# A change to a kernel

A Trainium2 kernel in raw Bass. Each change is traced through the code before it is run; then its result is given, and at the end why.

## The inputs

From the reference program:

~~~python
kernel_name = 'mk_conv_attn_hybrid_d4_conv_nchw512_r4_acbb0f'
~~~

The reference program's inputs, by name, type and shape:

~~~text
x: float32 [16, 128, 16, 16]
L0_conv_conv_w: float32 [32, 128, 1, 1]
L0_conv_conv_b: float32 [32]
L0_conv_conv_k_w: float32 [1, 2, 1, 1]
L0_conv_conv_k_b: float32 [1]
L0_conv_conv_k2_w: float32 [1, 2, 1, 1]
L0_conv_conv_k2_b: float32 [1]
L0_conv_conv_kernel_w: float32 [25, 1, 1, 1]
L0_conv_conv_kernel_b: float32 [25]
L0_conv_conv_kernel2_w: float32 [9, 1, 1, 1]
L0_conv_conv_kernel2_b: float32 [9]
L0_conv_adap_bias: float32 [32]
L0_conv_atrous_bias: float32 [32]
L0_conv_fuse_w: float32 [128, 64, 1, 1]
L0_conv_fuse_b: float32 [128]
L2_attn_Wq: float32 [128, 128]
L2_attn_bq: float32 [128]
L2_attn_Wk: float32 [128, 128]
L2_attn_bk: float32 [128]
L2_attn_Wv: float32 [128, 128]
L2_attn_bv: float32 [128]
L2_attn_Wo: float32 [128, 128]
L2_attn_bo: float32 [128]
L2_ffn_router_w: float32 [8, 128]
L2_ffn_w_gate: float32 [8, 128, 256]
L2_ffn_w_up: float32 [8, 128, 256]
L2_ffn_w_down: float32 [8, 256, 128]
L3_attn_Wq: float32 [128, 128]
L3_attn_Wkv: float32 [256, 128]
L3_ffn_Wg: float32 [128, 8]
L3_ffn_W: float32 [8, 128, 512]
L3_ffn_V: float32 [8, 128, 512]
L3_ffn_W2: float32 [8, 512, 128]
~~~

## The kernel

This version passes the check below. Parts that the changes do not touch are left out, as marked.

~~~python
from contextlib import ExitStack
import concourse.bass as bass
from concourse import mybir
F32 = mybir.dt.float32
F32R = mybir.dt.float32r
U32 = mybir.dt.uint32
I32 = mybir.dt.int32
ALU = mybir.AluOpType
ACT = mybir.ActivationFunctionType
AX_X = mybir.AxisListType.X
P = 128
N, C, H, W = 16, 128, 16, 16
PIX = H * W
TOK = N * PIX
TILES = TOK // P
# ... lines 16 to 20 left out
FR, FC = 21, 20
# ... lines 22 to 29 left out
    def __init__(self, eng, sem, base=0):
        self.eng, self.sem, self.n = eng, sem, base
# ... lines 32 to 39 left out
    def sb(self, name, shape, dt=F32):
        return self.ctx.enter_context(self.nc.sbuf_tensor(name, shape, dt))
    def sem(self, name):
        s = self.ctx.enter_context(self.nc.semaphore(name))
        Kit.used.append(s)
        return s
class Step:
# ... lines 47 to 54 left out
    def round(self):
        return self.i + self.c // self.width
# ... lines 57 to 69 left out
    def step(at, known=None):
# ... lines 71 to 98 left out
def variances(nc, step, stats, tmp, out, count):
    step(nc.vector.tensor_tensor(tmp, stats[:, :, 1], stats[:, :, 4], ALU.subtract))
# ... lines 101 to 103 left out
def adaptive_conv(nc, top, x_dram, cw_dram, cb_dram, f1_dram, f2_dram, fuse_dram, ab_dram, fb_dram,
                  taps_dram, scal_dram):
    X, ps = top.X, top.ps
    with ExitStack() as ctx:
# ... lines 108 to 132 left out
        fcol = k.sb("fcol", [P, N, FR * FC])
        frow = k.sb("frow", [P, N, FR * FC])
        fcol_v = fcol[:].rearrange("p n (r c) -> p n r c", c=FC)
        frow_v = frow[:].rearrange("p n (r c) -> p n r c", c=FC)
# ... lines 137 to 139 left out
        consts_ready, pads_ready = k.sem("consts_ready"), k.sem("pads_ready")
# ... lines 141 to 145 left out
        wimg_half, lone_ready, gk_ready = k.sem("wimg_half"), k.sem("lone_rd"), k.sem("gk_rd")
# ... lines 147 to 150 left out
        @block.sync
        def _(sp):
            for i in range(4):
                sp.dma_start(X[:, i * (TOK // 4):(i + 1) * (TOK // 4)],
                             x_dram[:, i * (TOK // 4):(i + 1) * (TOK // 4)]).then_inc(x_in[i], 16)
            for dst, src in ((cw, cw_dram), (cb, cb_dram), (f1, f1_dram), (f2, f2_dram), (fuse, fuse_dram),
                             (ab, ab_dram), (fb, fb_dram)):
                sp.dma_start(dst[:], src).then_inc(w_in, 16)
            sp.dma_start(taps[:], taps_dram).then_inc(taps_in, 16)
            sp.dma_start(scal[:], scal_dram.partition_broadcast(P)).then_inc(taps_in, 16)
        @block.gpsimd
        def _(pool):
            step = Chain(pool, pool_chain)
            step(nc.gpsimd.memset(top.ident[:], 1.0))
            step(nc.gpsimd.affine_select(out=top.ident[:], in_=top.ident[:], compare_op=ALU.is_equal, fill=0.0,
                                         base=0, pattern=[[-1, P]], channel_multiplier=1))
            step(nc.gpsimd.memset(gavg[:], 1.0 / GN_GROUP))
            gv = gavg[:].rearrange("p (g r) -> p g r", r=GN_GROUP)
            step(nc.gpsimd.affine_select(out=gv, in_=gv, compare_op=ALU.is_ge, fill=0.0, base=0,
                                         pattern=[[-GN_GROUP, P // GN_GROUP], [0, GN_GROUP]], channel_multiplier=1))
# ... lines 171 to 178 stand in the diff
            act.wait_ge(std_ready, 1)
            nc.scalar.activation(top.rstd[:], VAR, ACT.Sqrt, bias=top.eps5[:]).then_inc(std_ready, 1)
            act.wait_ge(shift_ready, 1)
            def normed(pair):
                for a in range(2):
                    n = 2 * pair + a
                    last = nc.scalar.activation(xn[:, bass.ds(n * PIX, PIX)], X[:, bass.ds(n * PIX, PIX)], ACT.Identity,
                                                bias=shift[:, bass.ds(n, 1)], scale=top.rstd[:, bass.ds(n, 1)])
                last.then_inc(xn_ready, 1)
            def features(pair, b):
                act.wait_ge(feat_ps, pair + 1)
                src = ps[:, b, :].rearrange("p (n r c) -> p n r c", n=2, c=W)
                for q in range(QUADS):
                    rows = slice(q * CM, (q + 1) * CM)
                    for dst, r0, c0 in ((fcol_v, 3, 3 - q), (frow_v, 3 - q, 2)):
                        o = dst[rows, bass.ds(2 * pair, 2), r0:r0 + H, c0:c0 + W]
                        last = nc.scalar.activation(o, src[rows], ACT.Relu, bias=cb[rows])
                last.then_inc(feat_act, 1)
            def lone_taps(pair):
                for a in range(2):
                    n = 2 * pair + a
                    act.wait_ge(wimg_used, n + 1)
                    for t in LONE:
                        last = nc.scalar.activation(wimg[:, a, t, :], f1[:], ACT.Copy,
                                                    scale=gk[:, 0, bass.ds(n, 1), t])
                    last.then_inc(lone_ready, 1)
            for pair in range(2):
# ... lines 206 to 212 stand in the diff
                    normed(2 * i + b + 2)
                    lone_taps(2 * i + b)
            for b in range(2):
                features(N // 2 - 2 + b, b)
                lone_taps(N // 2 - 2 + b)
        @block.tensor
        def _(pe):
            pe.wait_ge(mean_ready, 1)
            pe.wait_ge(consts_ready, 1)
            nc.tensor.matmul(MEAN, gavg[:], mean_c[:], start=True, stop=True).then_inc(mean_ps, 1)
            pe.wait_ge(var_ready, 1)
            nc.tensor.matmul(VAR, gavg[:], sq[:], start=True, stop=True).then_inc(var_ps, 1)
            pe.wait_ge(w_in, 7 * 16)
            pe.wait_ge(pooled_ready, 1)
            nc.tensor.matmul(G, cw[:], pooled[:], start=True, stop=True).then_inc(g_ps, 1)
            pe.wait_ge(g_ready, 1)
            nc.tensor.matmul(BIAS, fuse[:], ab[:], start=True, stop=True).then_inc(bias_ps, 1)
            def features(pair, b):
                pe.wait_ge(xn_ready, pair + 1)
                nc.tensor.matmul(ps[:, b, :], cw[:], xn[:, bass.ds(pair * 2 * PIX, 2 * PIX)],
                                 start=True, stop=True).then_inc(feat_ps, 1)
            def convolve(pair, b):
                for a in range(2):
                    pe.wait_ge(wimg_ready, 2 * pair + a + 1)
                    pe.wait_ge(lone_ready, 2 * pair + a + 1)
                    for t in range(TAP_TILES):
                        src, r0, c0 = (fcol_v, 1 + t, 1) if t < KS else (frow_v, 1 + t - KS, KS - 1)
                        rhs = src[:, bass.ds(2 * pair + a, 1), r0:r0 + H, c0:c0 + W]
                        last = nc.tensor.matmul(ps[:, 2 + b, a * PIX:(a + 1) * PIX], wimg[:, a, t, :],
# ... lines 242 to 260 left out
        def _(dve):
# ... lines 262 to 273 left out
            for n in range(N):
                if n % 4 == 0:
                    dve.wait_ge(x_in[n // 4], 16)
                last = nc.vector.bn_stats(stats[:, n, :], X[:, n * PIX:(n + 1) * PIX])
# ... lines 278 to 280 left out
            step(variances(nc, step, stats, dev[:], sq[:], PIX))
            dve.wait_ge(mean_ps, 1)
            step(nc.vector.tensor_copy(top.mean[:], MEAN))
            step(nc.vector.tensor_tensor(dev[:], mean_c[:], top.mean[:], ALU.subtract))
# ... lines 285 to 288 left out
            step(nc.vector.tensor_tensor(pooled[:], mean_c[:], top.mean[:], ALU.subtract))
# ... lines 290 to 297 left out
            for m in range(2):
# ... lines 299 to 308 left out
                nc.vector.scalar_tensor_tensor(gk[:, m, :, :], kimg[:], 0.0, each(counts[:, m, :]), ALU.max,
                                               ALU.mult).then_inc(gk_ready, 1)
                dve.wait_ge(gk_ready, m + 1)
# ... lines 312 to 324 left out
            def outputs(pair, b):
                dve.wait_ge(wimg_used, 2 * pair + 4)
                at = X[:, bass.ds(pair * 2 * PIX, 2 * PIX)]
                nc.vector.scalar_tensor_tensor(at, ps[:, 2 + b, :], cbias[:], at, ALU.add,
                                               ALU.add).then_inc(out_read, 1)
                dve.wait_ge(out_read, pair + 3)
                for a in range(2):
                    n = 2 * pair + a
                    nc.vector.bn_stats(top.gn_stats[:, bass.ds(n, 1), :].rearrange("p a s -> p (a s)"),
                                       X[:, bass.ds(n * PIX, PIX)])
            dve.sem_inc(wimg_used, 2)
            dve.sem_inc(out_read, 2)
            for a in range(2):
                stationary(0, a)
            with dve.Fori(0, N // 4 - 1) as i:
                for b in range(2):
                    for a in range(2):
                        stationary(2 * i + b + 1, a)
                    outputs(2 * i + b, b)
            for a in range(2):
# ... lines 345 to 351 stand in the diff
        k = Kit(nc, ctx)
        mean_c = k.sb("mean_c2", [P, N])
        dev = k.sb("dev2", [P, N])
        sq = k.sb("sq2", [P, N])
        shift = k.sb("shift", [P, N])
        pad = k.sb("pad", [P, 4, PH * PW])
        rows = k.sb("rows", [P, 4, PH * W])
        mid = k.sb("mid", [P, 4, PIX])
        gavg = top.gavg
        dve_chain = k.sem("dve_chain_b")
        mean_ready, mean_ps, var_ready, var_ps, std_ready, norm_ready = (
            k.sem(s) for s in ("b_mean_rd", "b_mean_ps", "b_var_rd", "b_var_ps", "b_std_rd", "b_norm_rd"))
        pad_ready, rows_half, rows_ready, mid_ready, tok_ps, tok_ready = (
            k.sem(s) for s in ("pad_rd", "rows_half", "rows_rd", "mid_rd", "tok_ps", "tok_rd"))
        MEAN, VAR = ps[:, 4, 0:N], ps[:, 4, N:2 * N]
        image = lambda n: X[:, bass.ds(n * PIX, PIX)]
        block = ctx.enter_context(nc.Block(no_gpsimd_drain=True))
        @block.sync
        def _(sp):
            load_next(sp)
        @block.scalar
        def _(act):
            act.wait_ge(var_ps, 1)
            nc.scalar.activation(top.rstd[:], VAR, ACT.Sqrt, bias=top.eps5[:]).then_inc(std_ready, 1)
            act.wait_ge(norm_ready, 1)
            act.sem_inc(tok_ready, 4)
            def normed(at, first, last):
                act.wait_ge(rows_ready, at.n + 1)
                inner = pad[:, at.b4, :].rearrange("p (r c) -> p r c", c=PW)[:, 1:1 + H, 1:1 + W]
                nc.scalar.activation(inner, image(at.n).rearrange("p (r c) -> p r c", c=W), ACT.Identity,
                                     bias=shift[:, bass.ds(at.n, 1)],
                                     scale=top.rstd[:, bass.ds(at.n, 1)]).then_inc(pad_ready, 1)
            def tokens(at, first, last):
                act.wait_ge(tok_ps, at.n + 5)
# ... lines 386 to 391 stand in the diff
            def middle(at, first, last):
                pool.wait_ge(rows_ready, at.n + 5)
                pool.wait_ge(tok_ps, at.n + 1)
# ... lines 395 to 400 stand in the diff
            nc.tensor.matmul(MEAN, gavg[:], mean_c[:], start=True, stop=True).then_inc(mean_ps, 1)
            pe.wait_ge(var_ready, 1)
            nc.tensor.matmul(VAR, gavg[:], sq[:], start=True, stop=True).then_inc(var_ps, 1)
            pe.sem_inc(tok_ps, 4)
            def transpose(at, first, last):
                pe.wait_ge(mid_ready, at.n + 1)
                pe.wait_ge(tok_ready, at.n + 1)
                for half in range(2):
                    o = ps[:, at.b4, half * P:(half + 1) * P]
                    row = half * P
                    nc.tensor.matmul(o, rows[:, at.b4, row:row + P], top.ident[:], start=True, stop=False)
                    nc.tensor.matmul(o, rows[:, at.b4, row + 2 * W:row + 2 * W + P], top.ident[:], start=False,
                                     stop=False)
                    ins = nc.tensor.matmul(o, mid[:, at.b4, row:row + P], top.ident[:], start=False, stop=True)
                ins.then_inc(tok_ps, 1)
            pipeline(pe, [(0, transpose)], N)
        @block.vector
        def _(dve):
            step = Chain(dve, dve_chain)
            stats = top.gn_stats
            channel_means(nc, step, stats, mean_c[:]).then_inc(mean_ready, 1)
            dve.wait_ge(mean_ready, 1)
            step(variances(nc, step, stats, dev[:], sq[:], PIX))
            dve.wait_ge(mean_ps, 1)
            step(nc.vector.tensor_copy(top.mean[:], MEAN))
            step(nc.vector.tensor_tensor(dev[:], mean_c[:], top.mean[:], ALU.subtract))
# ... lines 427 to 444 left out
def keep_warm(nc, top, products, bank, rhs=None):
# ... lines 446 to 461 left out
        nc.scalar.activation(top.ln_rstd[:], top.ln_rstd[:], ACT.Sqrt, bias=top.eps5[:]).then_inc(std_ready, 1)
    return on_vector, on_scalar
def wait_apart(eng, sem, value, passed):
    eng.wait_ge(sem, value)
    eng.sem_inc(passed, 1)
def image_loop(eng, body):
    body(0, 0, True, False)
    with eng.Fori(0, (N - 2) // 2) as i:
        for b in (1, 2):
            body(2 * i + b, b % 2, False, False)
    body(N - 1, (N - 1) % 2, False, True)
class AttentionWeights:
    def __init__(self, k):
        self.wq = k.sb("wq", [P, 2, P])
        self.wk = k.sb("wk", [P, 2, P])
        self.wv = k.sb("wv", [P, P])
        self.wo = k.sb("wo", [P, P])
        self.bq = k.sb("bq", [P, 2])
        self.bk = k.sb("bk", [P, 2])
# ... lines 481 to 486 stand in the diff
        for dst, src in ((self.wv, wv), (self.wo, wo), (self.bq, bq), (self.bk, bk), (self.bv, bv)):
            sp.dma_start(dst[:], src).then_inc(self.loaded, 16)
        for t in range(2):
            sp.dma_start(self.bo[:, t, :], bo.partition_broadcast(P)).then_inc(self.loaded, 16)
def softmax_attention(nc, top, weights):
    T, ps, ident = top.T, top.ps, top.ident
    NH, HD = 8, 16
    HG = 4
    SCALE = HD ** -0.5
# ... lines 496 to 502 stand in the diff
        lower = k.sb("lower", [P, 1])
        warm = k.sb("warm", [P, 1])
# ... lines 505 to 510 stand in the diff
        qa = k.sb("qa", [P, 2, 2, PIX], F32R)
        qb = k.sb("qb", [P, 2, 2, PIX], F32R)
        ka = k.sb("ka", [P, 2, 2, PIX], F32R)
        kl = k.sb("kl", [P, 2, PIX])
        kb = k.sb("kb", [P, 2, 2, PIX], F32R)
        negmax = k.sb("negmax", [P, 2, 2, P])
        vaug = k.sb("vaug", [P, 2, 2, NH, 32])
        prob = k.sb("prob", [P, NH, 2, PIX])
        heads_T = k.sb("heads_T", [P, 2, PIX])
        inv = k.sb("inv", [P, 2 * NH])
        heads = k.sb("heads", [P, 2, P])
        att = k.sb("att", [P, PIX])
        masks_ready, chain, chain2, zeros_ready, passed_pool, centred = (
            k.sem(f"c_{s}") for s in ("masks", "chain", "chain2", "zeros", "passed_pool", "centred"))
        xn_ready, xT_ps, xT_ready, q_ps, k_ps, v_ps = (
            k.sem(f"c_{s}") for s in ("xn_rd", "xT_ps", "xT_rd", "q_ps", "k_ps", "v_ps"))
        q_ready, k_ready, q_low_ready, qa_ready, ka_ready, kl_ready, kb_ready, v_ready = (
            k.sem(f"c_{s}") for s in ("q_rd", "k_rd", "q_low_rd", "qa_rd", "ka_rd", "kl_rd", "kb_rd", "v_rd"))
        max_ps, max_ready, maxT_ps, qb_ready, score_ps, prob_ready = (
# ... lines 530 to 533 left out
        Q = ps[:, 4, :].rearrange("p (g t) -> p g t", g=2)
        MAXT = Q
        K = ps[:, 5, :].rearrange("p (g t) -> p g t", g=2)
        PV = ps[:, 6, :].rearrange("p (g t) -> p g t", g=2)
        HEADS = ps[:, 6, :].rearrange("p (t g c) -> p t g c", t=2, g=2)
        ATT = ps[:, 6, 0:PIX]
        OUT = ps[:, 6, PIX:2 * PIX]
        XT = ps[:, 7, 0:PIX]
        V = ps[:, 7, PIX:2 * PIX]
# ... lines 543 to 552 left out
        def image_exists(known, ahead):
            return known is None or 0 <= known + ahead < N
# ... lines 555 to 557 left out
        def _(pool):
# ... lines 559 to 563 left out
            def splits(m, b, fresh=False):
# ... lines 565 to 571 left out
                nc.gpsimd.tensor_tensor(qa[:, b], q32[:, b], q_low[:], ALU.subtract).then_inc(qa_ready, 1)
# ... lines 573 to 577 left out
                nc.gpsimd.tensor_tensor(kl[:], k32[:, b], ka[:, b], ALU.subtract).then_inc(kl_ready, 1)
# ... lines 579 to 584 left out
            def normed(m, b):
                wait_apart(pool, xT_ps, m - 1, passed_pool)
                of_tile = lambda v: v[:, bass.ds(2 * m, 2)].unsqueeze(2).broadcast_to([P, 2, C])
                nc.gpsimd.tensor_tensor(xn[:, b], T[:, bass.ds(2 * m, 2), :], of_tile(top.ln_mean),
                                        ALU.subtract).then_inc(centred, 1)
                wait_apart(pool, centred, m - 1, passed_pool)
                nc.gpsimd.tensor_tensor(xn[:, b], xn[:, b], of_tile(top.ln_rstd), ALU.mult).then_inc(xn_ready, 1)
            splits(0, 0, True)
            splits(1, 1, True)
            normed(2, 0)
            def period(n, b, known):
                if image_exists(known, 3):
                    normed(n + 3, 1 - b)
                if image_exists(known, 2):
                    splits(n + 2, b)
            periods(pool, period)
        @block.scalar
        def _(act):
            norm_on_scalar(act)
            nc.scalar.activation(warm[:], top.eps5[:], ACT.Exp)
            act.wait_ge(w_in, 9 * 16)
            act.wait_ge(masks_ready, 1)
# ... lines 607 to 612 stand in the diff
                for g in range(2):
                    last = nc.scalar.activation(q32[:, b, g], Q[:, g], ACT.Identity, bias=bq[:, g:g + 1])
                last.then_inc(q_ready, 1)
            def keys(m, b):
                act.wait_ge(k_ps, m + 1)
                for g in range(2):
                    last = nc.scalar.activation(k32[:, b, g], K[:, g], ACT.Identity, bias=bk[:, g:g + 1])
                last.then_inc(k_ready, 1)
            def values(m, b, first=False):
                act.wait_ge(v_ps, m + 1)
                if not first:
                    act.wait_ge(pv_ps, 2 * m - 2)
                nc.scalar.activation(vaug[:, b, :, :, 1:1 + HD],
                                     V.rearrange("p (t h d) -> p t h d", t=2, d=HD), ACT.Copy).then_inc(v_ready, 1)
            def exps(n, h, known):
                act.wait_ge(score_ps, NH * n + h + 1)
                if known != 0:
                    act.wait_ge(pv_ps, 2 * n - 1 + h // HG)
                nc.scalar.activation(prob[:, h].rearrange("p t q -> p (t q)"), ps[:, h % 2, :], ACT.Exp,
                                     scale=SCALE).then_inc(prob_ready, 1)
            def unnormed(n):
                act.wait_ge(pv_ps, 2 * n + 2)
                nc.scalar.activation(heads_T[:], PV, ACT.Copy).then_inc(headsT_ready, 1)
# ... lines 636 to 645 left out
            def period(n, b, known):
# ... lines 647 to 650 left out
                if image_exists(known, 1):
                    values(n + 1, 1 - b, known == 0)
                exps(n, 2, known)
                exps(n, 3, known)
                if image_exists(known, 2):
                    transposed(n + 2, b)
                exps(n, 4, known)
                exps(n, 5, known)
                if image_exists(known, 2):
                    queries(n + 2, b)
                if known != 0:
                    attention(n - 1)
                exps(n, 6, known)
                exps(n, 7, known)
                if image_exists(known, 2):
                    keys(n + 2, b)
            periods(act, period)
            unnormed(N - 1)
            attention(N - 1)
        @block.tensor
        def _(pe):
            pe.wait_ge(w_in, 9 * 16)
            def transpose(m, b, first=False):
# ... lines 674 to 696 stand in the diff
                for t in range(2):
                    last = nc.tensor.matmul(V[:, t * P:(t + 1) * P], xT[:, b, t * P:(t + 1) * P], wv[:],
                                            start=True, stop=True)
                last.then_inc(v_ps, 1)
            def await_max_banks(m, h, first=False):
                if h == 0:
                    pe.wait_ge(qa_ready, m + 1)
                    pe.wait_ge(ka_ready, m + 1)
                if not first or h >= 2:
                    pe.wait_ge(max_ready, NH * m + h)
            def max_scores(m, b, h, t):
                g, rows = h // HG, slice(32 * (h % HG), 32 * (h % HG) + 32)
                ins = nc.tensor.matmul(ps[:, 2 + h % 2, t * PIX:(t + 1) * PIX],
                                       qa[rows, b, g, t * P:(t + 1) * P], ka[rows, b, g, :],
                                       start=True, stop=True)
                if t == 1:
                    ins.then_inc(max_ps, 1)
            def transpose_maxima(n, g):
                for t in range(2):
                    last = nc.tensor.transpose(MAXT[:, g, t * P:(t + 1) * P], negmax[:, t, g, :], ident[:])
                last.then_inc(maxT_ps, 1)
            def score(n, b, h, t, part):
                g, rows = h // HG, slice(32 * (h % HG), 32 * (h % HG) + 32)
                o = ps[:, h % 2, t * PIX:(t + 1) * PIX]
# ... lines 721 to 763 left out
            def output(n):
                pe.wait_ge(att_ready, n + 1)
                for t in range(2):
                    last = nc.tensor.matmul(OUT[:, t * C:(t + 1) * C], att[:, t * P:(t + 1) * P], wo[:],
# ... lines 768 to 788 left out
            def period(n, b, known):
                following = image_exists(known, 1)
# ... lines 791 to 800 left out
                if image_exists(known, 2):
# ... lines 802 to 808 left out
                if image_exists(known, 2):
# ... lines 810 to 819 left out
                if image_exists(known, 2):
# ... lines 821 to 828 left out
        def _(dve):
            step = Chain(dve, chain)
            nc.vector.memset(vaug[:, 0, :, :, 1:], 0.0)
            nc.vector.memset(vaug[:, 0, :, :, 0:1], 1.0).then_inc(zeros_ready, 1)
            nc.vector.memset(negmax[:], 0.0)
            rows = ident[:].rearrange("p (j r) -> p j r", r=32)
            XY = mybir.AxisListType.XY
            nc.vector.tensor_reduce(upper[:], rows[:, :, 0:HD], XY, ALU.add)
            nc.vector.tensor_reduce(lower[:], rows[:, :, HD:32], XY, ALU.add)
            nc.vector.tensor_reduce(one_row[:], rows[:, :, ROW_MAX:ROW_MAX + 1], XY, ALU.add).then_inc(masks_ready, 1)
            norm_on_vector(dve)
            dve.wait_ge(masks_ready, 1)
            def normed(m, b):
                for t in range(2):
                    last = nc.vector.tensor_scalar(
                        xn[:, b, t, :], T[:, 2 * m + t, :],
                        top.ln_mean[:, 2 * m + t:2 * m + t + 1], top.ln_rstd[:, 2 * m + t:2 * m + t + 1],
                        ALU.subtract, ALU.mult)
                last.then_inc(xn_ready, 1)
            def maxima(m, h):
                dve.wait_ge(max_ps, NH * m + h + 1)
                col = 32 * (h % HG) + ROW_MAX
# ... lines 851 to 856 stand in the diff
                                               ALU.add).then_inc(qb_ready, 1)
            def normalise(n):
                dve.wait_ge(heads_ps, n + 1)
                h = ps[:, 6, :].rearrange("p (h r) -> p h r", r=32)
                nc.vector.reciprocal(inv[:], h[:, :, 0]).then_inc(inv_ready, 1)
                dve.wait_ge(inv_ready, n + 1)
                nc.vector.tensor_tensor(heads[:].rearrange("p t (h d) -> p (t h) d", d=HD), h[:, :, 1:1 + HD],
                                        inv[:].unsqueeze(2).broadcast_to([P, 2 * NH, HD]),
                                        ALU.mult).then_inc(heads_ready, 1)
            def add_output(n):
                dve.wait_ge(out_ps, n + 1)
                dve.wait_ge(bo_added, n + 1)
                t = T[:, bass.ds(2 * n, 2), :].rearrange("p t c -> p (t c)")
                nc.vector.tensor_tensor(t, OUT, t, ALU.add).then_inc(tok_ready, 1)
            def statistics(n):
                dve.wait_ge(tok_ready, n + 1)
# ... lines 873 to 878 stand in the diff
            for h in (4, 5):
                maxima(0, h)
            def period(n, b, known):
                for h in (6, 7):
                    maxima(n, h)
                if image_exists(known, 1):
                    for h in (0, 1):
                        maxima(n + 1, h)
                queries_low(n, b, 1)
                if known != 0:
                    normalise(n - 1)
# ... lines 890 to 895 stand in the diff
                if known != 0:
                    add_output(n - 1)
                if image_exists(known, 1):
                    queries_low(n + 1, 1 - b, 0)
                if known != 0:
                    statistics(n - 1)
            periods(dve, period)
            normalise(N - 1)
            add_output(N - 1)
            statistics(N - 1)
def token_statistics(nc, top, n):
    for a in range(2):
        t = 2 * n + a
        last = nc.vector.bn_stats(top.ln_stats[:, bass.ds(t, 1), :].rearrange("p a s -> p (a s)"),
                                  top.T[:, bass.ds(t, 1), :].rearrange("p a c -> p (a c)"))
    return last
class Moe:
    E, TOP = 8, 2
    SLOT_TILES = (TOP * TOK + E * (P - 1)) // P
    def __init__(self, nc, k, hidden, tag):
# ... lines 916 to 934 left out
class WeightSplit:
    EVERY = 4
    def __init__(self, nc, k, moe, w_in_dram):
# ... lines 938 to 940 left out
        self.loaded = [k.sem(f"raw_in{b}") for b in range(2)]
        self.high_ready, self.low_ready = k.sem("w_high_rd"), k.sem("w_low_rd")
    def piece(self, w, j):
        return w[:, j // 2, (j % 2) * self.moe.F:(j % 2 + 1) * self.moe.F]
    def load(self, sp, j):
        if j >= 2:
            sp.wait_ge(self.low_ready, j - 1)
        sp.dma_start(self.raw[:, j % 2, :], self.piece(self.dram, j)).then_inc(self.loaded[j % 2], 16)
    def high(self, act):
        def body(at, first, last):
            j = at.n // self.EVERY
            if at.n % self.EVERY == 0 and j < self.pieces:
                act.wait_ge(self.loaded[j % 2], 16 * (j // 2 + 1))
                self.nc.scalar.activation(self.piece(self.moe.w_high, j), self.raw[:, j % 2, :],
                                          ACT.Copy).then_inc(self.high_ready, 1)
        return body
    def low(self, dve):
        def body(at, first, last):
            j = at.n // self.EVERY
            if at.n % self.EVERY == 2 and j < self.pieces:
                dve.wait_ge(self.high_ready, j + 1)
                self.nc.vector.tensor_tensor(self.piece(self.moe.w_low, j), self.raw[:, j % 2, :],
                                             self.piece(self.moe.w_high, j), ALU.subtract).then_inc(self.low_ready, 1)
        return body
def linear_attention(nc, top, wq_dram, wkv_dram, moe):
    T, ps, ident = top.T, top.ps, top.ident
# ... lines 967 to 969 left out
    with ExitStack() as ctx:
        k = Kit(nc, ctx)
        wq = k.sb("e_wq", [P, C])
# ... lines 973 to 975 left out
        xT = k.sb("e_xT", [P, 2, PIX])
        q_exp = k.sb("e_q_exp", [P, PIX])
        q_neg = k.sb("e_q_neg", [P, PIX])
        q = k.sb("e_q", [P, 2, PIX])
# ... lines 980 to 988 left out
        xn_ready, xT_ps, xT_ready, q_ps, kv_ps, q_parts, kv_parts, qf_ready, kf_ready = (
# ... lines 990 to 1005 left out
        XT = lambda b: ps[:, 4 * b, 0:PIX]
        Q = lambda b: ps[:, 4 * b, PIX:2 * PIX]
# ... lines 1008 to 1012 left out
        def _(sp):
            sp.dma_start(wq[:], wq_dram).then_inc(w_in, 16)
            sp.dma_start(wkv[:], wkv_dram).then_inc(w_in, 16)
# ... lines 1016 to 1049 left out
        def _(act):
# ... lines 1051 to 1054 left out
            def norm_factors(at, first, last):
# ... lines 1056 to 1060 left out
                for t in range(2):
                    ins = nc.scalar.activation(shift[:, at.b4, t:t + 1], neg_mean[:, at.b4, t:t + 1], ACT.Copy,
# ... lines 1063 to 1072 left out
            def transposed(at, first, last):
                act.wait_ge(xT_ps, at.n + 3)
                nc.scalar.activation(xT[:, at.b, :], XT(at.b), ACT.Copy).then_inc(xT_ready, 1)
            def parts(at, first, last):
                act.wait_ge(q_ps, at.n + 1)
                act.wait_ge(qf_ready, at.n + 2)
                nc.scalar.activation(q_neg[:], Q(at.b), ACT.Relu, scale=-1.0).then_inc(q_neg_ready, 1)
# ... lines 1080 to 1085 left out
                nc.scalar.activation(v[:, at.b, :, 0:C], KV(at.b)[:, :, 1, :], ACT.Copy)
# ... lines 1087 to 1090 left out
        def _(pe):
# ... lines 1092 to 1095 left out
            def transpose(at, first, last):
                pe.wait_ge(xn_ready, at.n + 1)
                pe.wait_ge(qf_ready, at.n + 1)
                for t in range(2):
                    ins = nc.tensor.transpose(XT(at.b)[:, t * P:(t + 1) * P], xn[:, at.b, t, :], ident[:])
                ins.then_inc(xT_ps, 1)
            def project(at, first, last):
                pe.wait_ge(xT_ready, at.n + 1)
                pe.wait_ge(kf_ready, at.n + 1)
                nc.tensor.matmul(Q(at.b), wq[:], xT[:, at.b, :], start=True, stop=True).then_inc(q_ps, 1)
                for t in range(2):
                    ins = nc.tensor.matmul(KV(at.b)[:, t].rearrange("p w c -> p (w c)"),
                                           xT[:, at.b, t * P:(t + 1) * P], wkv[:], start=True, stop=True)
# ... lines 1109 to 1124 left out
        def _(dve):
# ... lines 1126 to 1128 left out
            def moe_output(at, first, last):
                of_tile = lambda t: T[:, bass.ds(2 * at.n + t, 1), :].rearrange("p t c -> p (t c)")
                dve.wait_ge(ys_in[at.b4], 16 * 2 * moe.TOP * (at.round + 1))
# ... lines 1132 to 1150 left out
            def features(at, first, last):
                dve.wait_ge(q_parts, at.n + 3)
                dve.wait_ge(out_ps, at.n + 1)
                nc.vector.scalar_tensor_tensor(q[:, at.b, :], Q(at.b), 0.0, q_exp[:], ALU.max,
# ... lines 1155 to 1179 left out
def route(nc, top, moe, router_dram, w_in_dram, w_out_dram):
    T, ps, ident = top.T, top.ps, top.ident
    E, SLOT_TILES = moe.E, moe.SLOT_TILES
    TABLE = SLOT_TILES + SLOT_TILES % 2
    GROUP = 4
# ... lines 1185 to 1193 left out
    with ExitStack() as ctx:
        k = Kit(nc, ctx)
        sb = lambda name, shape, dt=F32: k.sb(f"{tag}_{name}", shape, dt)
        sem = lambda *names: [k.sem(f"{tag}_{s}") for s in names]
        router = sb("router", [P, E])
        xn = top.X[:].rearrange("p (t c) -> p t c", c=C)
        xT = sb("xT", [P, 2, GROUP * P])
        logits = sb("logits", [P, TILES, E])
        rest = sb("rest", [P, TILES, E])
        same = sb("same", [P, TILES, E])
        chosen = sb("chosen", [P, 2, TILES, E])
        both = sb("both", [P, TILES, E])
# ... lines 1206 to 1225 left out
        before = sb("before", [P, P])
# ... lines 1227 to 1236 left out
        xn_ready, xT_ps, xT_ready, logit_ps, logit_ready = sem("xn_rd", "xT_ps", "xT_rd", "logit_ps", "logit_rd")
# ... lines 1238 to 1246 left out
        def _(sp):
            sp.dma_start(router[:], router_dram).then_inc(router_in, 16)
            groups = moe.xn_dram.rearrange("(p g t) c -> g p t c", p=P, t=GROUP)
            for g in range(TILES // GROUP):
                sp.wait_ge(xn_ready, g + 1)
                sp.dma_start(groups[g], xn[:, g * GROUP:(g + 1) * GROUP, :]).then_inc(xn_stored, 16)
            if not moe.split:
                sp.dma_start(moe.w_in[:], w_in_dram).then_inc(moe.weights_in, 16)
            sp.dma_start(moe.w_out[:], w_out_dram).then_inc(moe.weights_in, 16)
            sp.wait_ge(xn_stored, 16 * (TILES // GROUP))
# ... lines 1257 to 1269 left out
        def _(act):
            norm_on_scalar(act)
            act.sem_inc(logit_ready, 2)
            def copy_group(g, b):
                act.wait_ge(xT_ps, g + 1)
                act.wait_ge(logit_ps, g + 1)
                nc.scalar.activation(xT[:, b, :], ps[:, b, :], ACT.Copy).then_inc(xT_ready, 1)
            def copy_logits(g, b):
                act.wait_ge(logit_ps, g + 3)
                nc.scalar.activation(logits[:, bass.ds(g * GROUP, GROUP), :].rearrange("p t e -> p (t e)"),
                                     ps[:, 2 + b, 0:GROUP * E], ACT.Copy).then_inc(logit_ready, 1)
# ... lines 1281 to 1291 left out
            def columns(g, b, first, last):
                act.wait_ge(tile_ready, g + 1)
                act.wait_ge(table_ps, g + 1)
                for t in range(GROUP):
                    ins = nc.scalar.activation(column[:, b, t], tile_hot[:, b, t], ACT.Copy,
# ... lines 1297 to 1300 left out
        def _(pe):
# ... lines 1302 to 1304 left out
            pe.sem_inc(xT_ready, 2)
            def transpose_group(g):
                pe.wait_ge(xn_ready, g + 1)
                pe.wait_ge(xT_ready, g + 1)
# ... lines 1309 to 1311 left out
            def logits_group(g):
                b = g % 2
                pe.wait_ge(xT_ready, g + 3)
                pe.wait_ge(logit_ready, g + 1)
                for t in range(GROUP):
                    last = nc.tensor.matmul(ps[:, 2 + b, t * E:(t + 1) * E], xT[:, b, t * P:(t + 1) * P],
# ... lines 1318 to 1342 left out
        def _(dve):
            step = Chain(dve, chain)
            norm_on_vector(dve)
            with dve.Fori(0, 2) as i:
                for t in range(TILES // 2):
                    tile = i * (TILES // 2) + t
                    ins = nc.vector.tensor_scalar(
                        xn[:, bass.ds(tile, 1), :].rearrange("p t c -> p (t c)"),
                        T[:, bass.ds(tile, 1), :].rearrange("p t c -> p (t c)"),
                        top.ln_mean[:, bass.ds(tile, 1)], top.ln_rstd[:, bass.ds(tile, 1)], ALU.subtract, ALU.mult)
# ... lines 1353 to 1358 left out
            for c, left in enumerate((logits, rest)):
# ... lines 1360 to 1364 left out
                if c == 0:
                    step(nc.vector.scalar_tensor_tensor(rest[:], chosen[:, 0], -1e30, logits[:], ALU.mult, ALU.add))
            nc.vector.tensor_tensor(both[:], chosen[:, 0], chosen[:, 1], ALU.add).then_inc(both_ready, 1)
            nc.vector.tensor_tensor(rank[:], best[:, 1], best[:, 0], ALU.subtract).then_inc(gap_ready, 1)
# ... lines 1369 to 1387 left out
            step(nc.vector.tensor_tensor(base[:], sums, used[:], ALU.subtract))
            step(nc.vector.tensor_tensor(place[:], src, total[:], ALU.subtract))
# ... lines 1390 to 1424 left out
            nc.vector.tensor_scalar(moe.gather[:], token[:], 1.0, 0.0, ALU.subtract, ALU.max)
# ... lines 1426 to 1429 left out
def experts(nc, top, moe, split=None):
    ps, ident = top.ps, top.ident
# ... lines 1432 to 1434 left out
    with ExitStack() as ctx:
        k = Kit(nc, ctx)
        sb = lambda name, shape, dt=F32: k.sb(f"{tag}_{name}", shape, dt)
        sem = lambda *names: [k.sem(f"{tag}_{s}") for s in names]
# ... lines 1439 to 1453 left out
        XT = lambda b: ps[:, 6, b * P:(b + 1) * P]
# ... lines 1455 to 1477 left out
        if moe.by_slot:
            @block.sync
            def _(sp):
                if split:
                    split.load(sp, 0)
                    split.load(sp, 1)
                for n in range(SLOT_TILES):
                    if split and n % 4 == 3:
                        j = n // 4 + 2
                        if j < split.pieces:
                            split.load(sp, j)
                    sp.wait_ge(y_ready, n + 3)
                    sp.dma_start(moe.y_dram[n * P:(n + 1) * P, :], y[:, n % 4, :]).then_inc(scattered[n % 4], 16)
        @block.tensor
        def _(pe):
# ... lines 1493 to 1504 left out
            def transpose_x(at, first, last):
                pe.wait_ge(gathered[at.b4], 16 * (at.round + 1))
                pe.wait_ge(xg_ready, at.n + 1)
                nc.tensor.transpose(XT(at.b), xg[:, at.b4, :], ident[:]).then_inc(xg_ps, 1)
            def gate_up(at, first, last):
# ... lines 1510 to 1515 left out
                else:
                    passes = ((xgT, moe.w_high), (xgT, moe.w_low), (xgT_low, moe.w_high))
                    for i, (x, w) in enumerate(passes):
                        for o, cols in ((GATE(at.b), slice(0, F)), (UP(at.b), slice(F, 2 * F))):
                            ins = nc.tensor.matmul(o, x[:, at.b, :], of_expert(w)[:, cols],
                                                   start=(i == 0), stop=(i == len(passes) - 1))
# ... lines 1522 to 1539 left out
        def _(act):
# ... lines 1541 to 1547 left out
            def copy_x(at, first, last):
                act.wait_ge(xg_ps, at.n + 5)
                nc.scalar.activation(xgT[:, at.b, :], XT(at.b), ACT.Copy).then_inc(xg_copied, 1)
            def copy_h(at, first, last):
                act.wait_ge(h_ps, at.n + 3)
                act.wait_ge(y_ps, at.n + 1)
                nc.scalar.activation(hT[:, at.b, :], HT(at.b), ACT.Copy).then_inc(hT_ready, 1)
            stages = [(0, gate), (-1, copy_x), (1, copy_h)]
            if split:
                written_out(stages + [(0, split.high(act))], SLOT_TILES)
# ... lines 1558 to 1560 left out
        def _(dve):
# ... lines 1562 to 1567 left out
            def result(at, first, last):
                dve.wait_ge(y_ps, at.n + 3)
                if at.reuses:
                    dve.wait_ge(scattered[at.b4], 16 * at.round)
                nc.vector.tensor_copy(y[:, at.b4, :], Y(at.b)).then_inc(y_ready, 1)
            def low_x(at, first, last):
                dve.wait_ge(xg_copied, at.n + 1)
                dve.wait_ge(gu_ps, at.n + 1)
                nc.vector.tensor_tensor(xgT_low[:, at.b, :], XT(at.b), xgT[:, at.b, :],
                                        ALU.subtract).then_inc(xg_ready, 1)
            low = []
            if moe.split:
                dve.sem_inc(xg_ready, 1)
                low = [(-1, low_x)]
            stages = low + [(0, hidden), (2, result)]
            if split:
                written_out(stages + [(0, split.low(dve))], SLOT_TILES)
            else:
                pipeline(dve, stages, SLOT_TILES)
def combine(nc, top, moe, out):
    T = top.T
    with ExitStack() as ctx:
# ... lines 1590 to 1599 left out
        def _(sp):
            parts = moe.y_dram.rearrange("(p i t c) d -> i p t c d", t=STEP, p=P, c=moe.TOP)
            for i in range(PARTS):
                sp.dma_start(ys[:, i * STEP:(i + 1) * STEP], parts[i]).then_inc(ys_in[i], 16)
            if out is not None:
                out_parts = out.rearrange("(i t p) c -> i p t c", t=STEP, p=P)
                for i in range(PARTS):
                    sp.wait_ge(added, i + 1)
                    sp.dma_start(out_parts[i], T[:, i * STEP:(i + 1) * STEP, :]).then_inc(stored, 16)
                sp.wait_ge(stored, 16 * PARTS)
        @block.scalar
        def _(act):
            for i in range(PARTS):
                act.wait_ge(ys_in[i], 16)
                for t in range(i * STEP, (i + 1) * STEP):
                    ins = nc.scalar.activation(ys[:, t, 1], ys[:, t, 1], ACT.Copy, scale=moe.weight[:, 1, t:t + 1])
# ... lines 1616 to 1639 left out
class Top:
    def __init__(self, nc, ctx):
# ... lines 1642 to 1644 left out
        self.ps = ctx.enter_context(nc.psum_tensor("ps", [P, 8, 512], F32))
# ... lines 1646 to 1655 left out
def layouts(i):
# ... lines 1657 to 1692 left out
    out |= {
        "wq": heads_apart(i["L2_attn_Wq"], 0, 2),
        "wk": heads_apart(i["L2_attn_Wk"], 0, 2),
        "wv": i["L2_attn_Wv"],
        "wo": i["L2_attn_Wo"],
        "bq": as_partitions(heads_apart(i["L2_attn_bq"][None], 0, 2)),
        "bk": as_partitions(heads_apart(i["L2_attn_bk"][None], 0, 2)),
        "bv": i["L2_attn_bv"][:, None],
        "bo": i["L2_attn_bo"],
        "lin_wq": i["L3_attn_Wq"].T,
        "lin_wkv": i["L3_attn_Wkv"].T,
    }
    def expert_weights(gate, up, down):
        e, f, c = down.shape
        return (np.concatenate([gate, up], axis=2).transpose(1, 0, 2),
                down.reshape(e, f // P, P, c).transpose(2, 0, 1, 3))
    out["d_router"] = i["L2_ffn_router_w"].T
    out["d_in"], out["d_out"] = expert_weights(i["L2_ffn_w_gate"], i["L2_ffn_w_up"], i["L2_ffn_w_down"])
    out["f_router"] = i["L3_ffn_Wg"]
    out["f_in"], out["f_out"] = expert_weights(i["L3_ffn_W"], i["L3_ffn_V"], i["L3_ffn_W2"])
    return {k: np.ascontiguousarray(v) for k, v in out.items()}
def program(nc, d, out):
    Kit.used.clear()
    with ExitStack() as ctx:
        top = Top(nc, ctx)
# ... lines 1718 to 1724 stand in the diff
        with ExitStack() as layer:
            moe = Moe(nc, Kit(nc, layer), 512, "f")
            with ExitStack() as first_layer:
                first = Moe(nc, Kit(nc, first_layer), 256, "d")
                route(nc, top, first, d["d_router"], d["d_in"], d["d_out"])
                with ExitStack() as side:
                    experts(nc, top, first, WeightSplit(nc, Kit(nc, side), moe, d["f_in"]))
                linear_attention(nc, top, d["lin_wq"], d["lin_wkv"], first)
            route(nc, top, moe, d["f_router"], d["f_in"], d["f_out"])
            experts(nc, top, moe)
            combine(nc, top, moe, out)
def kernel(**inputs):
    import concourse.bacc as _bacc
    from concourse.bass_utils import run_bass_kernel_spmd as _run
    nc = _bacc.Bacc("TRN2", target_bir_lowering=False, num_devices=1)
    laid_out = layouts(inputs)
    drams = {name: nc.dram_tensor(f"in_{name}", a.shape, mybir.dt.from_np(a.dtype), kind="ExternalInput").ap()
             for name, a in laid_out.items()}
    out = nc.dram_tensor("out_tokens", (TOK, C), F32, kind="ExternalOutput").ap()
# ... lines 1744 to 1746 left out
    return tokens.reshape(N, PIX, C).transpose(0, 2, 1).reshape(N, C, H, W)
~~~

## The check

Each version is built for the chip and then run in the instruction-level simulator with its race detector on. The run must end, and the outputs must be finite and agree with the reference within bounds. A version can fail by a data race, a semaphore race, a deadlock, NaN or inf, wrong values, a read of memory that it has not written, or a refusal by the build. The simulator fills memory that was never written with NaN and refuses most reads of bytes that still belong to an earlier tile.

## Change 1, to the kernel above

~~~diff
--- before.py
+++ after.py
@@ -171,8 +171,10 @@
             nc.gpsimd.affine_select(out=gv, in_=gv, compare_op=ALU.is_ge, fill=0.0, base=GN_GROUP - 1,
                                     pattern=[[GN_GROUP, P // GN_GROUP], [0, GN_GROUP]],
                                     channel_multiplier=-1).then_inc(consts_ready, 1)
-            nc.gpsimd.memset(fcol[:], 0.0)
-            nc.gpsimd.memset(frow[:], 0.0).then_inc(pads_ready, 1)
+            for n in range(0, N, 2):
+                nc.gpsimd.memset(fcol[:, n:n + 2], 0.0)
+                last = nc.gpsimd.memset(frow[:, n:n + 2], 0.0)
+            last.then_inc(pads_ready, 1)
         @block.scalar
         def _(act):
             act.wait_ge(var_ps, 1)
@@ -206,7 +208,6 @@
                 normed(pair)
             act.wait_ge(w_in, 7 * 16)
             act.wait_ge(pads_ready, 1)
-            act.wait_ge(gk_ready, 2)
             with act.Fori(0, N // 4 - 1) as i:
                 for b in range(2):
                     features(2 * i + b, b)
@@ -345,7 +346,7 @@
                 stationary(N // 2 - 1, a)
             outputs(N // 2 - 2, 0)
             outputs(N // 2 - 1, 1)
-def box_conv(nc, top, load_next):
+def box_conv(nc, top, weights, load_next):
     X, T, ps = top.X, top.T, top.ps
     PH, PW = H + 2, W + 2
     with ExitStack() as ctx:
@@ -386,6 +387,7 @@
                 nc.scalar.activation(T[:, bass.ds(2 * at.n, 2), :].rearrange("p t c -> p (t c)"),
                                      ps[:, at.b4, 0:2 * P], ACT.Copy).then_inc(tok_ready, 1)
             pipeline(act, [(-2, normed), (1, tokens)], N)
+            weights.round(nc, act)
         @block.gpsimd
         def _(pool):
             nc.gpsimd.memset(pad[:], 0.0).then_inc(rows_ready, 4)
@@ -395,6 +397,7 @@
                 nc.gpsimd.tensor_tensor(mid[:, at.b4, :], image(at.n), rows[:, at.b4, W:W + PIX],
                                         ALU.add).then_inc(mid_ready, 1)
             pipeline(pool, [(0, middle)], N)
+            weights.rest(nc, pool)
         @block.tensor
         def _(pe):
             pe.wait_ge(mean_ready, 1)
@@ -481,6 +484,18 @@
         self.bv = k.sb("bv", [P, 1])
         self.bo = k.sb("bo", [P, 2, P])
         self.loaded = k.sem("attention_weights_in")
+        self.qk_high = [k.sb(f"{s}_high", [P, 2, P], F32R) for s in ("wq", "wk")]
+        self.qk_low = [k.sb(f"{s}_low", [P, 2, P], F32R) for s in ("wq", "wk")]
+        self.high_ready, self.low_ready = k.sem("qk_high_rd"), k.sem("qk_low_rd")
+    def round(self, nc, act):
+        act.wait_ge(self.loaded, 9 * 16)
+        for w, high in zip((self.wq, self.wk), self.qk_high):
+            nc.scalar.activation(high[:], w[:], ACT.Copy).then_inc(self.high_ready, 1)
+    def rest(self, nc, pool):
+        for i, w in enumerate((self.wq, self.wk)):
+            pool.wait_ge(self.high_ready, i + 1)
+            nc.gpsimd.tensor_tensor(self.qk_low[i][:], w[:], self.qk_high[i][:], ALU.subtract).then_inc(self.low_ready, 1)
+        pool.wait_ge(self.low_ready, 2)
     def load(self, sp, wq, wk, wv, wo, bq, bk, bv, bo):
         for dst, src in ((self.wq, wq), (self.wk, wk)):
             sp.dma_start(dst[:].rearrange("p g c -> p (g c)"), src).then_inc(self.loaded, 16)
@@ -496,7 +511,8 @@
     ROW_MAX = HD
     with ExitStack() as ctx:
         k = Kit(nc, ctx)
-        wq, wk, wv, wo = weights.wq, weights.wk, weights.wv, weights.wo
+        (wq_high, wk_high), (wq_low, wk_low) = weights.qk_high, weights.qk_low
+        wv, wo = weights.wv, weights.wo
         bq, bk, bv, bo = weights.bq, weights.bk, weights.bv, weights.bo
         w_in = weights.loaded
         upper = k.sb("upper", [P, 1])
@@ -505,6 +521,9 @@
         one_row = k.sb("one_row", [P, 1])
         xn = k.sb("xn_c", [P, 2, 2, C])
         xT = k.sb("xT_c", [P, 2, PIX])
+        xT_high = k.sb("xT_high", [P, 2, PIX], F32R)
+        xT_low = k.sb("xT_low", [P, 2, PIX], F32R)
+        xT_rounded, xT_low_ready = k.sem("c_xT_rounded"), k.sem("c_xT_low_rd")
         q32 = k.sb("q32", [P, 2, 2, PIX])
         k32 = k.sb("k32", [P, 2, 2, PIX])
         q_low = k.sb("q_low", [P, 2, PIX], F32R)
@@ -607,6 +626,7 @@
             act.wait_ge(zeros_ready, 2)
             def transposed(m, b):
                 act.wait_ge(xT_ps, m + 1)
+                nc.scalar.activation(xT_high[:, b, :], XT, ACT.Copy).then_inc(xT_rounded, 1)
                 nc.scalar.activation(xT[:, b, :], XT, ACT.Copy).then_inc(xT_ready, 1)
             def queries(m, b):
                 act.wait_ge(q_ps, m + 1)
@@ -674,23 +694,29 @@
                 pe.wait_ge(xn_ready, m + 1)
                 if not first:
                     pe.wait_ge(v_ready, m)
+                    pe.wait_ge(xT_low_ready, m)
                 for t in range(2):
                     last = nc.tensor.transpose(XT[:, t * P:(t + 1) * P], xn[:, b, t, :], ident[:])
                 last.then_inc(xT_ps, 1)
+            def in_parts(out, high, low, b):
+                passes = ((high, xT_high), (low, xT_high), (high, xT_low))
+                for i, (w, x) in enumerate(passes):
+                    ins = nc.tensor.matmul(out, w, x[:, b, :], start=(i == 0), stop=(i == len(passes) - 1))
+                return ins
             def project_q(m, b, early=False):
-                pe.wait_ge(xT_ready, m + 1)
+                pe.wait_ge(xT_low_ready, m + 1)
                 if not early:
                     pe.wait_ge(qb_ready, 2 * m - 2)
                 elif m == 1:
                     pe.wait_ge(q_ready, 1)
                 for g in range(2):
-                    last = nc.tensor.matmul(Q[:, g], wq[:, g, :], xT[:, b, :], start=True, stop=True)
+                    last = in_parts(Q[:, g], wq_high[:, g, :], wq_low[:, g, :], b)
                 last.then_inc(q_ps, 1)
             def project_k(m, b, first=False):
                 if not first:
                     pe.wait_ge(k_ready, m)
                 for g in range(2):
-                    last = nc.tensor.matmul(K[:, g], wk[:, g, :], xT[:, b, :], start=True, stop=True)
+                    last = in_parts(K[:, g], wk_high[:, g, :], wk_low[:, g, :], b)
                 last.then_inc(k_ps, 1)
             def project_v(m, b):
                 pe.wait_ge(xT_ready, m + 1)
@@ -851,6 +877,9 @@
                 nc.vector.tensor_reduce(negmax[:, :, h // HG, col:col + 1],
                                         ps[:, 2 + h % 2, :].rearrange("p (t k) -> p t k", t=2), AX_X, ALU.max,
                                         negate=True).then_inc(max_ready, 1)
+            def transposed_low(m, b):
+                dve.wait_ge(xT_rounded, m + 1)
+                nc.vector.tensor_tensor(xT_low[:, b, :], XT, xT_high[:, b, :], ALU.subtract).then_inc(xT_low_ready, 1)
             def queries_low(n, b, g):
                 dve.wait_ge(maxT_ps, 2 * n + g + 1)
                 nc.vector.scalar_tensor_tensor(qb[:, b, g], qa[:, b, g], upper[:], MAXT[:, g], ALU.mult,
@@ -873,6 +902,8 @@
                 token_statistics(nc, top, n)
             normed(0, 0)
             normed(1, 1)
+            transposed_low(0, 0)
+            transposed_low(1, 1)
             for h in range(HG):
                 maxima(0, h)
             queries_low(0, 0, 0)
@@ -890,6 +921,8 @@
                 if image_exists(known, 1):
                     for h in (2, 3):
                         maxima(n + 1, h)
+                if image_exists(known, 2):
+                    transposed_low(n + 2, b)
                 if image_exists(known, 1):
                     for h in (4, 5):
                         maxima(n + 1, h)
@@ -1718,7 +1751,7 @@
         adaptive_conv(nc, top, *[d[n] for n in ("x", "cw", "cb", "f1", "f2", "fuse", "ab", "fb", "taps", "scal")])
         with ExitStack() as attention:
             weights = AttentionWeights(Kit(nc, attention))
-            box_conv(nc, top, lambda sp: weights.load(
+            box_conv(nc, top, weights, lambda sp: weights.load(
                 sp, *[d[n] for n in ("wq", "wk", "wv", "wo", "bq", "bk", "bv", "bo")]))
             softmax_attention(nc, top, weights)
         clear_semaphores(nc)
~~~

### Trace

1. The hunks, in order.
- Pool in `adaptive_conv`: the two memsets become 16 memsets over image pairs of `fcol` and `frow`; `pads_ready` moves to the last one.
- ACT in `adaptive_conv`: `act.wait_ge(gk_ready, 2)` is removed; it touches `gk` and `gk_ready`.
- `box_conv` gains the argument `weights`.
- ACT in `box_conv` ends with `weights.round`; Pool ends with `weights.rest`.
- `AttentionWeights`: new F32R tiles `qk_high`, `qk_low` of shape [P, 2, P], and semaphores `high_ready`, `low_ready`.
- `softmax_attention`: new names; F32R tiles `xT_high`, `xT_low`; semaphores `xT_rounded`, `xT_low_ready`.
- `transposed` adds an ACT copy of `XT` (bank 7) into `xT_high`.
- `transpose` waits on `xT_low_ready`; `in_parts` makes three passes into `Q` (bank 4) and `K` (bank 5); `project_q` waits on `xT_low_ready` instead of `xT_ready`.
- DVE gains `transposed_low`, which reads `XT` and `xT_high`, in the prologue and in `period`.
- `program` passes `weights`.

2. Padding memsets. n runs 0, 2, ..., 14, so the slices 0:2 through 14:16 cover all 16 images of both tiles. The increment sits on the memset of `frow[:, 14:16]`. Does it cover the earlier 15? The Trainium skill, GPSIMD Engine Reference, states that consecutive Pool instructions are no barrier between cores, but that each core takes its own 16 partitions of each instruction in turn and completion needs all eight cores. Each core therefore reaches the last memset after its share of the others. `act.wait_ge(pads_ready, 1)` remains before the first `features`.

3. The removed wait: who writes `gk`? DVE, in `for m in range(2)`:
`nc.vector.scalar_tensor_tensor(gk[:, m, :, :], ...).then_inc(gk_ready, 1)` followed by `dve.wait_ge(gk_ready, m + 1)`.
ACT reads it in `lone_taps`: `scale=gk[:, 0, bass.ds(n, 1), t]`. With the wait gone, the waits ACT passes before the first read are `var_ps`, `std_ready`, `shift_ready`, `w_in`, `pads_ready`, `feat_ps >= 1` and `act.wait_ge(wimg_used, n + 1)`. Does one of them follow the write of `gk[:, 0]`?

4. Test `wimg_used`. DVE executes `dve.sem_inc(wimg_used, 2)` after the definitions of `stationary` and `outputs`, so after the loop over m. That increment is a sequencer instruction, which on its own signals no completion. It comes, however, after `dve.wait_ge(gk_ready, 1)` and `dve.wait_ge(gk_ready, 2)`, and those counts come from increments attached to the writes of `gk` themselves. The chain is: write of `gk[:, m]` completes, `gk_ready` reaches 2, DVE passes its wait, `wimg_used` becomes 2.
- n = 0 needs 1 and n = 1 needs 2; both are first met by the jump from 0 to 2.
- n = 2 needs 3, n = 7 needs 8, n = 15 needs 16; these need PE increments from `convolve`.
Could PE raise `wimg_used` first? `convolve` waits on `lone_ready >= 2 * pair + a + 1`, which ACT raises only inside `lone_taps` after its own wait on `wimg_used`. So the first increment is DVE's. The removed wait is implied by `act.wait_ge(wimg_used, n + 1)`.

5. Weight split. `round` waits for `loaded >= 144`; `load` issues 2 + 5 + 2 = 9 DMAs of 16 each, which matches. ACT writes `wq_high`, then `wk_high`, raising `high_ready` to 1 and 2. Pool waits for i + 1 before each subtraction; that chain also carries the DMA completion of `wq` and `wk` to Pool. All operands are in SBUF, legal for Pool, and F32R outputs from Pool already occur at `qa`. The two Pool subtractions write different tiles. `pool.wait_ge(self.low_ready, 2)` holds Pool until both land, before the block ends. PE reads the four tiles in the next block with no wait of its own on `low_ready`; the block exit is builder code and not printed. The printed chain: `low_ready >= 2` implies `high_ready >= 2`, so all four writes are complete before Pool's stream leaves the block.

6. `in_parts` flags. For g = 0, columns 0:256 of bank 4 get start, accumulate, accumulate-with-stop. For g = 1 the start clears the written-bits of the whole bank, but group 0 is closed by then and its data stays. No two groups interleave in bank 4 or 5. Shapes: stationary [128, 128], moving [128, 256], output 256 fp32 columns, all F32R.

7. Writers of `xT_high` and `xT_low`. `project_q(m)` waits for `xT_low_ready >= m + 1`, which DVE raises after `xT_rounded >= m + 1`, so both tiles are written. `project_k(m)` has no such wait; the PE call order is in left-out lines. Reuse of slot b: ACT rewrites `xT_high[:, b]` for m after `xT_ps >= m + 1`, attached to a PE transpose issued after the projections of m − 2, and matmuls complete in program order. DVE's read for m − 2 is covered by `pe.wait_ge(xT_low_ready, m)`. `xT_low[:, b]` follows the same chain through `xT_rounded`.

8. Deadlock? m = 0: transpose, ACT copies, DVE subtracts, `xT_low_ready` = 1. `transpose(1)` needs `xn_ready >= 2` from `normed(1, 1)`, which precedes `transposed_low(0, 0)`, and `xT_low_ready >= 1`. In period n, `transposed_low(n + 2)` needs `transposed(n + 2)`, which ACT issues after `exps(n, 3)`; those need `queries_low(n, b, 0)` from the previous period. ACT's `queries(n + 2)` needs `xT_low_ready >= n + 3`, raised after `maxima(n + 1, 3)`. For n = 13 the count reaches 16. Whether PE issues max scores 0 to 3 of image n + 1 before `project_q(n + 2)` is in left-out lines; the printed lines show no cycle.

9. Bank 7 holds `XT = ps[:, 7, 0:PIX]` and `V = ps[:, 7, PIX:2 * PIX]`. For m = 0, ACT issues the `xT_high` copy with `then_inc(xT_rounded, 1)`, then at once the `xT` copy from the same `XT`. DVE waits only for `xT_rounded >= 1` and reads `XT`. Nothing orders DVE's read after ACT's second copy: `transposed_low` has no wait on `xT_ready`. The Trainium skill, PSUM — Partial Sum Buffer, states that two engines on one bank and quadrant at once collide, read against read included. Both reads span all 128 partitions of bank 7 and are released by the same event.

10. A second pair in bank 7. `project_v(m)` waits on `xT_ready >= m + 1` and writes `V`. That wait says nothing of DVE's read. If PE calls `project_q(m)` before it, `xT_low_ready` orders the two; that call order is left out. If `project_v(0)` comes first, a PE write meets DVE's read in bank 7, and `values` may then overlap as well.

11. Weighing. Steps 2, 4, 6 and 7 close on printed lines, and step 8 finds no cycle. The fault left standing is step 9: ACT's second copy and DVE's subtraction both read bank 7 with no ordering, on every image from m = 0, and they start together. Step 10 adds a possible write against read in the same bank. The forecast is a PSUM bank conflict at the first `transposed_low`, with a remaining chance that the detector lets two readers pass.

Verdict before the run: it fails with a data race (chance of passing: 33 in 100).

### Result

The version failed with a data race.

~~~text
PsumBankConflict: PSUM bank conflict (core 0): DVE READ(ps) and the earlier Activation READ(ps) both use PSUM bank 7, partitions 0-31, and nothing orders them: the earlier instruction is Activation instruction #152 and engine DVE is only synchronized with Activation instructions through #151.
Prior Instruction I-2248 : ACT Activation out=[dt.float32@xT_c_set:[[512, 128], [1, 256]]] in=[dt.float32@ps_set+3584:[[4096, 128], [1, 256]], 0, 1, 0] func=ActivationFunctionType.Copy  update:S[c_xT_rd]++1
Current Instruction I-3708 : DVE TensorTensor wait:S[c_xT_rounded]>=1 out=[dt.float32r@xT_low_set:[[512, 128], [1, 256]]] in=[dt.float32@ps_set+3584:[[4096, 128], [1, 256]], dt.float32r@xT_high_set:[[512, 128], [1, 256]]] op=AluOpType.subtract  update:S[c_xT_low_rd]++1
~~~

## Trying a fix

Step 9 found it: Activation #152 is the `c_xT_rd` copy of bank 7, while I-3708 waits only for `c_xT_rounded` >= 1, hence #151. DVE must wait for `xT_ready`. Step 10's slip needs `project_v` to wait for `xT_low_ready` before writing the same bank.

~~~diff
--- before.py
+++ after.py
@@ -721,4 +721,5 @@
             def project_v(m, b):
                 pe.wait_ge(xT_ready, m + 1)
+                pe.wait_ge(xT_low_ready, m + 1)
                 for t in range(2):
                     last = nc.tensor.matmul(V[:, t * P:(t + 1) * P], xT[:, b, t * P:(t + 1) * P], wv[:],
@@ -880,4 +881,5 @@
             def transposed_low(m, b):
                 dve.wait_ge(xT_rounded, m + 1)
+                dve.wait_ge(xT_ready, m + 1)
                 nc.vector.tensor_tensor(xT_low[:, b, :], XT, xT_high[:, b, :], ALU.subtract).then_inc(xT_low_ready, 1)
             def queries_low(n, b, g):
~~~

The DVE read now follows both ACT copies, and each write of `V` follows the DVE read, so `values` does too. The first wait needs only the next ACT instruction. The second could close a cycle if a left-out PE line calls `project_v` early, but `project_q` already needs the same count. Hidden faults in left-out call order remain; a pass is the likelier outcome. Chance of passing: 83 in 100.

The patched version passed the check.

The patched version passed; it was not run on a chip. The wait on `xT_ready` cures the fault and makes the kept `xT_rounded` wait redundant. "Step 10's slip" is too firm: that step left it to left-out call order. The `project_v` wait, untested alone, is redundant if `project_q` comes first; otherwise it orders PE's write of `V` after DVE's read of the same bank, which is needed. Which case holds is in left-out lines.

## Why change 1 failed

The rule is in the Trainium skill, PSUM — Partial Sum Buffer: two engines on one bank and quadrant at once collide, read against read included. Before the change no printed DVE line of `softmax_attention` read bank 7, so ACT's copy into `xT` needed no order against DVE.

A chip would be harmed if the two reads overlap: that page reports a `PSUM_COLLISION` error and mostly wrong data for colliding readers.

The trace in hindsight. Step 9 decided it. Its words that both reads are released by the same event, repeated in step 11 as starting together, are inexact: the second copy has no wait of its own and merely follows ACT's first copy in ACT's order, while DVE waits for that copy's increment. Step 11 is also wrong that steps 4 and 7 close on printed lines: step 7 itself leaves `project_k`'s place to left-out lines, and the PE increments of `wimg_used` in step 4 are not printed. Neither slip changes the verdict.

Steps 4, 5, 7, 8 and 10 rested in part on left-out lines. The message settles step 11's doubt, since the detector refuses two unordered readers. The patched version orders step 10's possible pair whatever the call order; whether that pair was real in the failing version was not run. The removed `gk_ready` wait, the split memsets, the weight split and the waits on `xT_low_ready` all remain in the patched version, so steps 2, 4, 5 and 8 hold in the simulator.

To carry over. When a change adds an access to a PSUM tile on another engine, list every access to the same bank and quadrant by the other engines and check that each is ordered against the new one: a wait for the producer of its SBUF operand may not cover the last of them. Two reads by different engines on one bank and quadrant also need ordering.
